# A change to a kernel

A Trainium2 kernel in raw Bass. Each change is traced through the code before it is run; then its result is given, and at the end why.

## The inputs

From the reference program:

~~~python
kernel_name = 'mk_adaln_ffn_d2_seqx_r4_a8d78d'
~~~

The reference program's inputs, by name, type and shape:

~~~text
x: float32 [8, 512, 256]
itok_B_0_3: int32 [8]
itok_B_0_8: int32 [8]
L0_cond_lora_A: float32 [4, 16, 256]
L0_cond_lora_B: float32 [4, 256, 16]
L0_cond_lang_embed: float32 [4, 256]
L0_ffn_clip_x: float32 [1]
L0_ffn_clip_down: float32 [1]
L0_ffn_w_gate: float32 [704, 256]
L0_ffn_w_up: float32 [704, 256]
L0_ffn_w_down: float32 [256, 704]
L1_cond_W1: float32 [10, 256, 64]
L1_cond_b1: float32 [10, 64]
L1_cond_W2: float32 [10, 64, 256]
L1_cond_b2: float32 [10, 256]
L1_cond_gamma: float32 [10, 256]
L1_cond_beta: float32 [10, 256]
L1_ffn_Wr: float32 [256, 9]
L1_ffn_Wg: float32 [9, 256, 704]
L1_ffn_Wu: float32 [9, 256, 704]
L1_ffn_Wd: float32 [9, 704, 256]
~~~

## The kernel

This version passes the check below. Parts that the changes do not touch are left out, as marked.

~~~python
from contextlib import ExitStack
import concourse.bass as bass
from concourse import mybir
P = 128
T = 4096
H = 256
I = 704
NB = 8
E = 9
REG = T + P
TILES = T * 2 // P + E - 1
DUMMY = E * REG
ROWS = DUMMY + P
PAY = 260
EW = 4 * I + 6 * H
# ... lines 16 to 22 left out
AX = mybir.AxisListType.X
# ... lines 24 to 30 left out
class Queues:
# ... lines 32 to 42 left out
    def put(self, eng, name, waits, build, by=1):
        self.wait(eng, [w for w in waits if w is not None])
        if name is None:
            self.lists[eng].append(build)
            return None
        if name not in self.sems:
            self.sems[name] = self.ctx.enter_context(self.nc.semaphore("s_" + name))
            self.count[name] = 0
        self.count[name] += by
        s = self.sems[name]
        self.lists[eng].append(lambda e: build(e).then_inc(s, by))
        return (name, self.count[name])
# ... lines 55 to 61 stand in the diff
        put, dma = q.put, q.dma
        Xs = nc.dram_tensor("rows", (ROWS, PAY), F32, kind="Internal").ap()
        big = ctx.enter_context(nc.sbuf_tensor("big", [P, E * EW], F32))
        small = ctx.enter_context(nc.sbuf_tensor("small", [P, 14000], F32))
        ps = ctx.enter_context(nc.psum_tensor("ps", [P, 8, 512], F32))
        psf = ps[:, :, :].rearrange("p a b -> p (a b)")
        bigf = big[:, :]
        bigh = bigf.bitcast(F16)
        def carve(base, at, shape, dt=F32):
            n = 1
            for s in shape:
                n *= s
            words = n if dt not in (BF16, F16) else (n + 1) // 2
            v = base[:, at[0]:at[0] + words]
            at[0] += words
            if dt != F32:
                v = v.bitcast(dt)
            if dt in (BF16, F16):
                v = v[:, 0:n]
            if len(shape) == 2:
                v = v.rearrange("p (a b) -> p a b", a=shape[0])
            if len(shape) == 3:
                v = v.rearrange("p (a b c) -> p a b c", a=shape[0], b=shape[1])
            return v
        a = [0]
        ident = carve(small, a, [P])
        onesf = carve(small, a, [P])
# ... lines 89 to 104 left out
        ids = carve(small, a, [16], I32)
        cl = carve(small, a, [2])
        sig = carve(small, a, [2])
        sc = carve(small, a, [16])
# ... lines 109 to 116 left out
        WrS = carve(small, a, [2, E])
# ... lines 118 to 127 left out
        xsc = carve(small, a, [8])
        spread = carve(small, a, [P])
        identh = carve(small, a, [P], F16)
        row5 = carve(small, a, [1])
        common = a[0] = a[0] + -a[0] % 8
# ... lines 133 to 139 stand in the diff
        wgT = carve(small, a, [2, 6 * P], BF16)
# ... lines 141 to 151 stand in the diff
        hq = carve(big, a7, [2, 6, 256], BF16)
        x1 = carve(big, a7, [3, 512])
        x1T = carve(big, a7, [2, 2, 256])
        assert a7[0] <= 8 * EW
        xk = carve(small, a, [2, 512])
        hT1 = carve(small, a, [2, 256])
        st6 = carve(small, a, [2, 2, 6])
        mv = carve(small, a, [2, 2, 2])
        vpe = carve(small, a, [2, 2])
# ... lines 161 to 167 stand in the diff
        exd = carve(small, a, [4])
        poh = carve(small, a, [8 * E])
        m1, k1, m2, k2, ws, rws = [carve(small, a, [4]) for _ in range(6)]
        pk = carve(small, a, [8])
        OH = carve(small, a, [2, 36], BF16)
# ... lines 173 to 179 stand in the diff
        GE = carve(small, a, [TILES, E])
        GA = carve(small, a, [TILES, E])
        tt9 = [carve(small, a, [E]) for _ in range(7)]
        t72 = [carve(small, a, [TILES]) for _ in range(3)]
# ... lines 184 to 186 left out
        U = [carve(small, a, [TILES]) for _ in range(3)]
# ... lines 188 to 191 left out
        xsT = [carve(small, a, [4, P], F16) for _ in range(2)]
# ... lines 193 to 224 left out
        k0 = put("pool", "const", [], lambda e: e.memset(ident, 0.0))
# ... lines 226 to 230 left out
        k0 = put("pool", "const", [], lambda e: e.memset(padT, 0.0))
# ... lines 232 to 248 left out
        k0 = put("pool", "const", [k0], lambda e: e.iota(padT[:, 259:260].bitcast(I32), [[0, 1]], base=T,
                 channel_multiplier=1))
        kid = put("pool", "const", [k0], lambda e: e.tensor_copy(identb, ident))
        kidh = put("pool", "const", [], lambda e: e.tensor_copy(identh, ident))
        for z in (wgT, wuT):
            kz = put("dve", "edge", [], lambda e, z=z: e.memset(z[:, :, I:6 * P], 0.0))
        put("dve", "edge", [], lambda e: e.memset(stg[64:128, 5, :], 1.0))
        kedge = put("dve", "edge", [], lambda e: e.memset(stu[64:128, 5, :], 1.0))
        hl = {}
# ... lines 258 to 270 left out
        def half_load(n, eng="sp"):
            k, j = divmod(n, 3)
            v, nm = slot_in(n), f"hp{n}" if n < AHEAD else f"hl{j if k < E - 1 else 3}"
            def load(e):
# ... lines 275 to 277 left out
                s_ = q.sems[nm]
                v3 = v.rearrange("p (c n) -> p c n", c=6)
                e.dma_start(v3[:, 0:5, :], Wd[x_, 0:640].rearrange("a (c p) n -> p (a c) n", p=P)).then_inc(s_, 16)
                e.dma_start(v3[0:64, 5, :], Wd[x_, 640:704].rearrange("a p n -> p (a n)")).then_inc(s_, 16)
                return e.dma_start(v3[64:128, 5, :], Wd[x_, 640:704].rearrange("a p n -> p (a n)"))
            if j == 2:
                if nm not in q.sems:
                    q.sems[nm] = ctx.enter_context(nc.semaphore("s_" + nm))
# ... lines 286 to 295 left out
        def expert(e, eng, k):
            if (eng, k) not in held:
                held[eng, k] = e.value_load(permI[0:1, k:k + 1], min_val=0, max_val=E - 1)
            return held[eng, k]
        def half_sum(n, waits=()):
            m = put("act", "hsum", [hl["in", n], *waits], lambda e: e.activation(
                halves_out(n)[0], slot_in(n), ACT.Square, accum_out=col(wsum, n)))
            hl["sum", n] = put("act", "hsum", [m], lambda e: e.activation(col(wsb, n), col(wsum, n), ACT.Copy))
# ... lines 304 to 310 stand in the diff
            m = put("dve", name, [m], lambda e: e.tensor_scalar(un, un, 2.0 ** -100, 2.0 ** -14, ALU.max, ALU.mult))
            return put("dve", name, [m], lambda e: e.reciprocal(scl, un))
        def half_scale(n):
            un = col(wun, n)
            m = put("dve", "hsc", [hl["top", n]], lambda e: e.tensor_scalar(
                un.bitcast(I32), top(n).bitcast(I32), 1, EXPO, ALU.logical_shift_right, ALU.bitwise_and))
            m = put("dve", "hsc", [m], lambda e: e.tensor_scalar(un, un, 2.0 ** -113, 2.0 ** 49, ALU.max, ALU.mult))
            hl["sc", n] = m = put("dve", "hsc", [m], lambda e: e.reciprocal(col(wsc, n), un))
# ... lines 319 to 323 left out
        def half_lo(n, part=(0, 1)):
# ... lines 325 to 327 left out
            hl["lo" if part[-1] else "lo0", n] = m = put("dve", "hlo", [hl["hi", n]], lambda e: e.scalar_tensor_tensor(
                lo[:, a_:b_], slot_in(n)[:, a_:b_], col(wsc, n), hi[:, a_:b_], ALU.mult, ALU.subtract))
            if n % 3 == 2 and part[-1] == 1:
                hl["lo", n] = put("dve", "hlo", [m], lambda e: e.tensor_copy(lo[64:128, 5 * H:6 * H], hi[64:128, 5 * H:6 * H]))
        def unscale(n):
            k, j = divmod(n, 3)
            src = col(wun if j == 2 else wunx, n)
            t0 = -(-16 * k // 3)
            hl["U", n] = put("dve", "U", [hl["sc", n], hl.get(("x", n)), hl.get(("U", n - 3)), tk["one_of"]], lambda e: e.scalar_tensor_tensor(
# ... lines 337 to 342 stand in the diff
        lx = []
        cdone = [None] * NB
        tdone = [None] * NB
        def load_x(b, waits):
            lx.append(dma("sp", f"xin{b % 2}", waits, lambda e: e.dma_start(
                xin[:, b % 2], xT[:, :, 512 * b:512 * b + 512].rearrange("c p n -> p c n"))))
        lora = []
        def load_lora(b):
            def three(e):
                v = e.value_load(ids[0:1, b:b + 1], min_val=0, max_val=3)
                s = q.sems[f"lora{b}"]
                e.dma_start(AT[:, b:b + 1, :], loraA[bass.ds(v, 1)].rearrange("a p k -> p a k")).then_inc(s, 16)
                e.dma_start(BT[0:16, b:b + 1, :], loraB[bass.ds(v, 1)].rearrange("a r d -> r a d")).then_inc(s, 16)
                return e.dma_start(embS[:, b:b + 1, :], emb[bass.ds(v, 1)].rearrange("a p k -> p a k"))
            q.sems[f"lora{b}"] = ctx.enter_context(nc.semaphore(f"s_lora{b}"))
# ... lines 358 to 370 left out
        lg = load_w("wg", stg, wg)
# ... lines 372 to 374 left out
        lu = load_w("wu", stu, wu)
        project(0)
# ... lines 377 to 382 stand in the diff
        dma("sp", "clip", [], lambda e: e.dma_start(cl[:, 0:1], clips[0].partition_broadcast(P)))
        lcl = dma("sp", "clip", [], lambda e: e.dma_start(cl[:, 1:2], clips[1].partition_broadcast(P)))
        def quant_w(j, st, n, qb, landed, free):
            m = put("dve", "wq", [landed, kedge], lambda e: e.tensor_reduce(swg[:, j, 0:n], st, AX, ALU.max,
# ... lines 387 to 396 left out
        ev = {}
# ... lines 398 to 420 left out
        def expand(b):
# ... lines 422 to 426 left out
            for k in range(2):
                cdone[b] = put("act", "cT", [pc[b], lora[b]], lambda e, b=b, k=k: e.activation(
                    cT[:, b, 512 * k:512 * k + 512], ps[:, 2 + 2 * (b % 2) + k, :], ACT.Identity,
                    bias=embS[:, b, k:k + 1]))
# ... lines 431 to 436 left out
        for i in range(2, NB + 1):
            if i < NB:
                project(i)
            if i == 3:
                quant(2)
            kmx = expand(i - 1)
# ... lines 443 to 458 stand in the diff
            return put("dve", "sc", [m], lambda e: e.reciprocal(sc[:, col + 1:col + 2], sc[:, col:col + 1]))
        kx = scale(0, mx, kmx, 0)
        for j in range(2):
            kcs = put("dve", "cs", [kx], lambda e, j=j: e.tensor_scalar(cs[:, j, :], swg[:, j, :], sc[:, 0:1], None, ALU.mult))
        S = 16
        first_done = [pc[NB - 1], tdone[NB - 1], cdone[NB - 1]]
        tk = {}
        def mk(kind, s):
# ... lines 467 to 480 stand in the diff
            if name not in q.sems:
                q.sems[name] = ctx.enter_context(nc.semaphore("s_" + name))
                q.count[name] = 0
            q.count[name] += 80
            tk["par", b] = dma("sp", name, [*(first_done if b < 3 else []), mk("aff", 2 * b - 5)], params)
        def load_xk(s):
            tk["xk", s] = dma("sp", f"xk{s % 2}", [*(first_done if s < 2 else []), mk("x1T", s - 2)], lambda e: e.dma_start(
# ... lines 488 to 493 left out
        xqd, gu_use = {}, {}
        sil, prod, freeu = {}, {}, {}
        def quant_x(b):
            m = put("act", "xm", [kx, cdone[b]], lambda e: e.activation(cT[:, b, :], cT[:, b, :], ACT.Copy, bias=MAGIC,
                                                                       scale=sc[:, 1:2]))
            m = put("dve", "xq", [m, gu_use.get(b - 2)], lambda e: e.tensor_scalar(
                xq[:, b % 2, :], cT[:, b, :], MAGIC + 127.0, MAGIC, ALU.min, ALU.subtract))
            xqd[b] = put("dve", "xq", [m], lambda e: e.tensor_scalar(xq[:, b % 2, :], xq[:, b % 2, :], -128.0, None,
                                                                     ALU.max))
        quant_x(0)
        kone = put("dve", "one", first_done, lambda e: e.memset(hT1[64:65, :, :], 1.0))
        n = 0
# ... lines 506 to 512 stand in the diff
                                lambda e, j=j, k=k, wT=wT, w=w, s=s, b=b, c=c: e.matmul(
                                    ps[0:w, 4 * j + s, :], wT[:, k, P * c:P * c + w],
                                    xq[:, b % 2, 512 * k:512 * k + 512], start=(k == 0), stop=(k == 1)))
                gu_use[b] = m
                sil[n] = put("act", "sil", [m, kcs, prod.get(n - 4)], lambda e, w=w, s=s, c=c: e.activation(
                    sgb[0:w, s, :], ps[0:w, s, :], ACT.Silu, scale=cs[0:w, 0, c:c + 1]))
# ... lines 519 to 530 left out
                if b == NB - 1 and c == 4:
# ... lines 532 to 534 left out
            for c0, c1, o in ((0, 6, b),) if b < NB - 1 else ((4, 6, NB),):
                khm = put("dve", "hmx", [prod[n - 1], pooled], lambda e, b=b, c0=c0, c1=c1, o=o: e.tensor_reduce(
                    hmx[:, o:o + 1], hB[:, b, c0:c1], AXY, ALU.max, apply_absolute_value=True))
        kh = scale(2, hmx, khm, 1)
        ksd = put("dve", "dg", [kh], lambda e: e.tensor_scalar(SD, swg[:, 2, 0:2], sc[:, 2:3], None, ALU.mult))
        l0 = [kh, gu_use[NB - 1], sil[n - 1]]
        EARLY = 2
        def st_hy(s):
            v = hB[:, s // 2, :, 256 * (s % 2):256 * (s % 2) + 256]
            tk["hy", s] = put("act", "hy", [kh], lambda e: e.activation(v, v, ACT.Copy, bias=MAGIC, scale=sc[:, 3:4]))
            if s >= EARLY:
                tk["hu", s] = put("act", "hy", [tk["hy", s], mk("pd", s - 2), kneg, *l0], lambda e: e.activation(
                    hq[:, s % 2], v, ACT.Relu, bias=negm))
# ... lines 548 to 557 left out
        def st_down(s):
            for k in range(2):
                for c in range(6):
                    w = CW[c]
                    tk["pd", s] = put("pe", "pd", [*l0, mk("hq", s), mk("x1T", s - 2)], lambda e, k=k, c=c, w=w: e.matmul(
                        ps[:, s % 2, 256 * k:256 * k + 256], wdT[0:w, c, P * k:P * k + P], hq[0:w, s % 2, c, :],
                        start=(c == 0), stop=(c == 5)))
        def st_x1T(s):
            for k in range(2):
# ... lines 567 to 582 stand in the diff
                out[256 * s:256 * s + 256, :].rearrange("(t p) n -> p t n", p=P), v.rearrange("p (t n) -> p t n", t=2)))
        def st_hd(s):
            b = s // 2
            for k in range(2):
                tk["hd", s] = put("pe", "hd", [mk("x1T", s), mk("par", b), mk("relu", s - 1)], lambda e, k=k: e.matmul(
                    ps[0:64, 3, 0:256], W1S[:, b % 3, 64 * k:64 * k + 64], x1T[:, s % 2, k, :],
                    start=(k == 0), stop=(k == 1)))
        def st_relu(s):
            b = s // 2
            tk["relu", s] = put("act", "relu", [tk["hd", s], mk("par", b), mk("ad", s - 2)], lambda e: e.activation(
                hT1[0:64, s % 2, :], ps[0:64, 3, 0:256], ACT.Relu, bias=b1S[0:64, b % 3, :]))
# ... lines 594 to 607 stand in the diff
            tk["rstd", s] = put("pool", "rstd", [m, mk("aff", s - 2)], lambda e: e.tensor_tensor(
                rstd[:, r, :], vpe[:, r, :], mhalf, ALU.pow))
            tk["id", s] = put("pool", "id", [*scattered_rows(b - 4)], lambda e: e.iota(
# ... lines 611 to 617 stand in the diff
            for t in range(2):
                tk["aff", s] = put("dve", "aff", [tk["rstd", s], tk["g", s], tk["bsc", b]], lambda e, t=t: e.scalar_tensor_tensor(
                    pv[:, t, 0:H], pv[:, t, 0:H], rstd[:, r, t:t + 1], bS[:, b % 3, :], ALU.mult, ALU.add))
# ... lines 621 to 644 stand in the diff
            return put("dve", name, waits, lambda e: e.tensor_tensor(o, i0, i1, op))
        def red(name, waits, o, i0, op):
# ... lines 647 to 664 stand in the diff
            m = tt("rt", [m], Eq, L2, bc(m2), ALU.is_equal)
            m = tt("rt", [m], Eq, Eq, D4, ALU.mult)
            m = red("rt", [m], k2, Eq, ALU.max)
            mo2 = tt("rt", [m], oh2, D4, bc(k2), ALU.is_equal)
            o3 = OH[:, b % 2, :].rearrange("p (t n) -> p t n", t=4)
            tk["oh", b] = tt("rt", [mo2, mk("rk", b - 2)], o3, oh1, oh2, ALU.add)
        def st_rank(b):
            oh = OH[:, b % 2, :]
# ... lines 673 to 679 stand in the diff
            tk["place", b] = tt("rt", [tk["rk", b], k0, mk("route", b - 1)], pos,
                                ps[:, 6, 128:164].rearrange("p (t n) -> p t n", t=4),
                                base.rearrange("p (a n) -> p a n", a=1).to_broadcast([P, 4, E]), ALU.add)
            tk["pos", b] = tt("rt", [tk["place", b]], base, ps[:, 6, 192:201], base, ALU.add)
        def st_route2(b):
            pv = pay[b % 4]
# ... lines 686 to 694 left out
            tk["route", b] = put("dve", "rt", [m4], lambda e: e.tensor_copy(pv[:, :, 258], pk[:, 0:4]))
        def st_scatter(b, half):
            for t in range(2 * half, 2 * half + 2):
                for k in range(2):
                    tk["sc", b, t] = dma("pool", f"sc{b % 4}{t}", [tk["route", b], tk["aff", 2 * b + half], tk["id", 2 * b + half]], lambda e, t=t, k=k:
                        e.indirect_dma_start(out=Xs[:, :], out_offset=bass.IndirectOffsetOnAxis(
                            ap=posI[b % 4][:, k, t:t + 1], axis=0), in_=pay[b % 4][:, t, :], in_offset=None))
                scattered.append(tk["sc", b, t])
        scattered = []
        kgb = None
        for r, v in enumerate((gam, bet)):
            kgb = dma("sp", "gb", l0, lambda e, r=r, v=v: e.dma_start(gb[0:80, r, :], v.rearrange("a (u n) -> (a u) n", n=32)))
# ... lines 707 to 717 stand in the diff
                "p (n a) -> p n a", a=1).to_broadcast([P, E, E])
        def st_perm():
            m = tt("pm", [tk["pos", 5]], key, base, RB, ALU.subtract)
            m = put("dve", "pm", [m], lambda e: e.scalar_tensor_tensor(key, key, 16.0, D4[:, 0, :], ALU.mult, ALU.add))
            m = tt("pm", [m], cmp9, bc9(key, True), bc9(key, False), ALU.is_gt)
            m = red("pm", [m], key, cmp9, ALU.add)
# ... lines 724 to 727 left out
        def st_first():
            m = put("dve", "pm", [tk["perm"]], lambda e: e.tensor_scalar(row5, perm[:, 0:1], float(REG), None, ALU.mult))
            m = put("dve", "pm", [m], lambda e: e.tensor_scalar(rowF[:, 0:SOLO], io72[:, 0:SOLO], 128.0, row5, ALU.mult, ALU.add))
            put("dve", "pm", [m], lambda e: e.tensor_copy(rowI[:, 0:SOLO], rowF[:, 0:SOLO]))
            tk["first"] = put("dve", "pm", [m], lambda e: e.tensor_scalar(slotF[:, 0:SOLO], rowF[:, 0:SOLO], pcol, None, ALU.add))
        def cond(i):
# ... lines 734 to 758 stand in the diff
                scale_beta(i // 2 - 1)
            if 0 <= rb < NB:
# ... lines 761 to 770 stand in the diff
                load_xk(i)
            at(2, st_xst)
            scattered.clear()
            b = (i - 5) // 2 + 3
            if i >= 5 and i % 2 == 1 and 3 <= b < NB:
                load_l1(b)
        last = NB - 1
        cnt, nt, cum, step9, one9, tmp, nts = tt9
        e72, r72, d72 = t72
        c72 = cum.rearrange("p (a n) -> p a n", a=1).to_broadcast([P, TILES, E])
        a72 = step9.rearrange("p (a n) -> p a n", a=1).to_broadcast([P, TILES, E])
# ... lines 782 to 788 stand in the diff
            m1_ = put("dve", "tb", [], lambda e: e.memset(one9, 1.0))
            m = put("dve", "tb", [m], lambda e: e.tensor_scalar(tmp, cnt, 1.0 / 128, 127.0 / 256, ALU.mult, ALU.add))
            m = put("dve", "tb", [m], lambda e: e.tensor_scalar(nt, tmp, MAGIC, MAGIC, ALU.add, ALU.subtract))
            mp = tt("tb", [tk["perm"]], step9, perm[:, 1:E + 1], perm[:, 0:E], ALU.subtract)
            m = tt("tb", [m], srt9, hot9, bc9(nt, True), ALU.mult)
            m = red("tb", [m], nts, srt9, ALU.add)
# ... lines 795 to 820 left out
        def pads():
            tk["pads"] = []
            for e_ in range(E):
                def padded(e, e_=e_):
                    v = e.value_load(baseI[0:1, e_:e_ + 1], min_val=0, max_val=DUMMY - P)
                    return e.dma_start(Xs[bass.ds(v, P), :], padT)
# ... lines 827 to 833 stand in the diff
        def load_rows(t):
            def rows(e):
                v = e.value_load(rowI[0:1, t:t + 1], min_val=0, max_val=DUMMY)
                return e.dma_start(xs_(t), Xs[bass.ds(v, P), :])
            if t < SOLO:
                lb = 4 if t == 0 else 5
                ready = [tk["first"], tk["hq", S - 1], tk["pd", S - 1]] + [m for b in range(lb - 3, lb + 1) for m in scattered_rows(b)]
            else:
                ready = [tk["rowI"], *tk["rows"]] + ([mk("xlo", t - 5), mk("wc", t - 5)] if t >= SOLO + 5 else [])
            tk["xs", t] = dma("sp", f"xs{t % 5}", ready, rows)
        def x_hi(t):
            tk["xhi", t] = put("act", "xhi", [mk("xs", t), mk("xp", t - 2)], lambda e: e.activation(
                xh_(t)[:, 0, :], xs_(t)[:, 0:H], ACT.Copy))
        def x_lo(t):
            tk["xlo", t] = put("dve", "xlo", [mk("xhi", t), mk("xp", t - 2)], lambda e: e.tensor_tensor(
                xh_(t)[:, 1, :], xs_(t)[:, 0:H], xh_(t)[:, 0, :], ALU.subtract))
# ... lines 850 to 856 stand in the diff
                xsT_(t), psx[:, 0:4 * P].rearrange("p (k n) -> p k n", k=4)))
        off = {}
        def converted(t, j):
            return [hl[w, 3 * k + j] for k in range(E) if -(-16 * k // 3) <= t for w in ("hi", "lo")]
        def proj(t, j, free):
            def first(e):
                off[t] = e.value_load(offI[0:1, t:t + 1], min_val=0, max_val=(E - 1) * 2 * EW)
# ... lines 864 to 870 stand in the diff
                        ps[:, 2 * j + h, 0:352], xsT_(t)[:, 2 * xp + k, :],
                        bigh[:, bass.ds((off[t] if o is None else o) + wp * EW + (2 * j + k) * I + 352 * h, 352)], start=(n == 0), stop=(n == 5)))
            tk[("gate", "up")[j], t] = m
        def unscaled(t, j):
            return [hl["U", 3 * k + j] for k in range(E) if -(-16 * k // 3) <= t] if t >= SOLO else [hl["sc", j], hl.get(("x", j))]
# ... lines 876 to 907 left out
        def side(t):
            x_, w_ = xs_(t), wt_(t)
            put("pool", "wc", [tk["xs", t], mk("add", t - 9)], lambda e: e.tensor_copy(tok_(t), x_[:, 259:260].bitcast(I32)))
            m = put("pool", "wc", [mk("yw", t - 9), tk["first"] if t < SOLO else tk["slotF"]], lambda e: e.tensor_scalar(
                w_[:, 0:1], x_[:, 258:259], slotF[:, t:t + 1], 1.0, ALU.is_equal, ALU.subtract))
            put("pool", "wc", [m], lambda e: e.tensor_scalar(w_[:, 1:2], w_[:, 0:1], x_[:, 257:258], None, ALU.mult))
            tk["wc", t] = put("pool", "wc", [m], lambda e: e.tensor_scalar(w_[:, 2:3], w_[:, 0:1], 1.0, x_[:, 256:257], ALU.add, ALU.mult))
        def weigh(t):
# ... lines 916 to 922 stand in the diff
            if t >= SOLO:
                put("pool", None, [tk["turnI"], mk("add", t - 2)], lambda e: after_turn(e, t))
            tk["add", t] = dma("pool", f"add{t % 2}", [tk["yw", t], *stored, *(tk["pads"] if t >= SOLO else [mk("add", t - 2)])], lambda e: e.indirect_dma_start(
                out=out[:, :], out_offset=bass.IndirectOffsetOnAxis(ap=tok_(t), axis=0),
                in_=yw_(t), in_offset=None, compute_op=ALU.add))
        def after_turn(e, t):
            name, value = tk["add", t - 1]
            v = e.value_load(turnI[0:1, t:t + 1], min_val=0, max_val=E + 1)
            with e.If_ne(e.to_reg(v), 0):
# ... lines 932 to 942 stand in the diff
        half_sum(2)
        half_scale(1)
        half_hi(1)
# ... lines 946 to 952 stand in the diff
        half_lo(1)
        x_lo(0)
        turn_rows(0)
        evac_rows(0)
# ... lines 957 to 963 stand in the diff
        side(0)
        side(1)
# ... lines 966 to 968 left out
        split = {n for n in begin if n < 3 * E - 3}
# ... lines 970 to 1019 left out
        q.wait("sp", [tk["add", TILES - 1], tk["add", TILES - 2], *stored, *tk["pads"]])
        block = ctx.enter_context(nc.Block())
        @block.sync
        def _(e):
# ... lines 1024 to 1026 left out
        def _(e):
# ... lines 1028 to 1030 left out
        def _(e):
# ... lines 1032 to 1034 left out
        def _(e):
# ... lines 1036 to 1038 left out
        def _(e):
            for f in q.lists["pool"]:
                f(e)
def kernel(x, itok_B_0_3, itok_B_0_8, L0_cond_lora_A, L0_cond_lora_B, L0_cond_lang_embed, L0_ffn_clip_x,
           L0_ffn_clip_down, L0_ffn_w_gate, L0_ffn_w_up, L0_ffn_w_down, L1_cond_W1, L1_cond_b1, L1_cond_W2,
           L1_cond_b2, L1_cond_gamma, L1_cond_beta, L1_ffn_Wr, L1_ffn_Wg, L1_ffn_Wu, L1_ffn_Wd):
    import numpy as np
# ... lines 1046 to 1048 left out
    def split(a, k):
        a = np.asarray(a)
        lead, n = a.shape[:-2], a.shape[-1]
# ... lines 1052 to 1058 stand in the diff
        "loraA": split(np.swapaxes(np.asarray(L0_cond_lora_A), 1, 2), 2),
        "loraB": np.swapaxes(np.asarray(L0_cond_lora_B), 1, 2),
        "emb": split(np.asarray(L0_cond_lang_embed).reshape(4, 256, 1), 2),
        "clip_x": np.asarray(L0_ffn_clip_x),
        "clip_down": np.asarray(L0_ffn_clip_down),
        "wg": np.asarray(L0_ffn_w_gate),
        "wu": np.asarray(L0_ffn_w_up),
# ... lines 1066 to 1088 left out
~~~

## The check

Each version is built for the chip and then run in the instruction-level simulator with its race detector on. The run must end, and the outputs must be finite and agree with the reference within bounds. A version can fail by a data race, a semaphore race, a deadlock, NaN or inf, wrong values, a read of memory that it has not written, or a refusal by the build. The simulator fills memory that was never written with NaN and refuses most reads of bytes that still belong to an earlier tile.

## Change 1, to the kernel above

~~~diff
--- before.py
+++ after.py
@@ -55,7 +55,7 @@
     def dma(self, eng, name, waits, build):
         return self.put(eng, name, waits, build, 16)
 def build_program(nc, xT, id0, id1, loraA, loraB, emb, clips, wg, wu, wd, W1, b1, W2, b2, gam, bet,
-                  Wr, Wg, Wu, Wd, out):
+                  LT, Wr, Wg, Wu, Wd, out):
     ctx = ExitStack()
     with ctx:
         q = Queues(nc, ctx)
@@ -133,7 +133,7 @@
         a = [common]
         xin = carve(small, a, [2, 2, 512])
         AT = carve(small, a, [NB, 32])
-        BT = carve(small, a, [NB, H])
+        BT = carve(big, [1400], [NB, H])
         embS = carve(small, a, [NB, 2])
         tT = carve(small, a, [2, 512])
         xq = carve(small, a, [2, 1024], BF16)
@@ -141,11 +141,12 @@
         wuT = carve(small, a, [2, 6 * P], BF16)
         sgb = carve(small, a, [4, 512])
         ub = carve(small, a, [2, 512])
+        stages_end = a[0]
         assert a[0] <= 14000, a
         a = [common]
         W1S = carve(small, a, [3, P])
         b1S = carve(small, a, [3, 1])
-        W2S = carve(small, a, [3, H])
+        W2S = carve(small, a, [3, 2 * (P + E)])
         gS = carve(small, a, [3, H])
         bS = carve(small, a, [3, H])
         a7 = [7 * EW]
@@ -161,7 +162,6 @@
         rstd = carve(small, a, [2, 2])
         pay_at = a[0]
         pay = [carve(small, a, [4, PAY]) for _ in range(4)]
-        lnT = carve(small, a, [2, 512])
         Lg, Eq, L2, pos = [carve(small, a, [4, E]) for _ in range(4)]
         ohF = carve(small, a, [8 * E])
         df = carve(small, a, [4])
@@ -173,7 +173,15 @@
         posI = [carve(small, a, [2, 4], I32) for _ in range(4)]
         gb = carve(small, a, [2, 32])
         cmp9, hot9 = [carve(small, a, [E, E]) for _ in range(2)]
+        a[0] = max(a[0], stages_end)
+        TG = carve(small, a, [NB, P + 2 * E])
+        bWr = carve(small, a, [NB * E])
+        W2G = carve(small, a, [NB * E])
         assert a[0] <= 14000, a
+        al = [0]
+        LTs = carve(big, al, [NB, 134])
+        GT, BW = [carve(big, al, [NB, 2, E]) for _ in range(2)]
+        assert al[0] <= 1400
         a = [common]
         ag = [common]
         hTE = [carve(small, ag, [11, P], F16) for _ in range(2)]
@@ -304,7 +312,7 @@
         def top(n):
             return ps[:, 7 if n < 3 else 5, 0:1]
         def half_top(n):
-            hl["top", n] = put("pe", "htopp", [hl["sum", n], hl.get(("sc", n - 1)), tk["lnT", S - 1] if n == 3 else None], lambda e: e.matmul(
+            hl["top", n] = put("pe", "htopp", [hl["sum", n], hl.get(("sc", n - 1)), tk["lgt", S - 2 if n == 0 else S - 1] if n in (0, 3) else None], lambda e: e.matmul(
                 top(n), onesb, col(wsb, n), start=True, stop=True))
         def pow2(name, waits, top, un, scl):
             m = put("dve", name, waits, lambda e: e.tensor_scalar(un.bitcast(I32), top.bitcast(I32), EXPO, None, ALU.bitwise_and))
@@ -337,6 +345,13 @@
                 U[j][:, t0:TILES], one_of[:, t0:TILES, k], src, U[j][:, t0:TILES], ALU.mult, ALU.add))
         dma("sp", "ids", [], lambda e: e.dma_start(ids[0:1, 0:8], id0))
         lid = dma("sp", "ids", [], lambda e: e.dma_start(ids[0:1, 8:16], id1))
+        for b in range(NB):
+            def across(e, b=b):
+                v = e.value_load(ids[0:1, 8 + b:9 + b], min_val=0, max_val=9)
+                return e.dma_start(LTs[:, b:b + 1, :], LT[bass.ds(v, 1)].rearrange("a p k -> p a k"))
+            llt = dma("pool", "lt", [lid], across)
+        kti = put("pool", "const", [k0], lambda e: e.tensor_copy(
+            TG[:, :, E:E + P], ident.rearrange("p (a n) -> p a n", a=1).to_broadcast([P, NB, P])))
         def load_w(name, dst, src):
             dma("sp", name, [], lambda e: e.dma_start(dst[:, 0:5, :], src[0:640].rearrange("(c p) h -> p c h", p=P)))
             return dma("sp", name, [], lambda e: e.dma_start(dst[0:64, 5, :], src[640:704]))
@@ -377,6 +392,7 @@
         load_lora(2)
         project(1)
         load_lora(3)
+        lwr = dma("sp", "wr", [], lambda e: e.dma_start(WrS, Wr))
         ld = dma("sp", "wd", [], lambda e: e.dma_start(std, wd.rearrange("(c p) i -> p c i", p=P)))
         for b in range(4, NB):
             load_lora(b)
@@ -443,16 +459,38 @@
             if i <= 3:
                 turn(i - 1)
             if i == NB:
-                lwr = dma("sp", "wr", [], lambda e: e.dma_start(WrS, Wr))
                 lpad = dma("sp", "pad", [k0], lambda e: e.dma_start(out[T:T + P, :], padT[:, 0:H]))
                 lpad = dma("sp", "pad", [k0], lambda e: e.dma_start(Xs[DUMMY:DUMMY + P, :], padT))
         ev = ev[2]
+        def gate_cols(k):
+            return TG[:, :, 0:E] if k else TG[:, :, E + P:E + P + E]
+        def per_batch(v):
+            return v.rearrange("p (b n) -> p b n", b=NB)
+        for k in range(2):
+            wr_ = WrS[:, k:k + 1, :].to_broadcast([P, NB, E])
+            for to, at_ in ((GT, 130), (BW, 132)):
+                kgt = put("dve", "rg", [lwr, llt], lambda e, to=to, at_=at_, k=k, wr_=wr_: e.tensor_tensor(
+                    to[:, :, k, :], wr_, LTs[:, :, at_ + k:at_ + k + 1].to_broadcast([P, NB, E]), ALU.mult))
+        for to, bank in ((GT, 6), (BW, 7)):
+            for k in range(2):
+                kcol = put("pe", "rgp", [kgt, ev, k0], lambda e, to=to, bank=bank, k=k: e.matmul(
+                    per_batch(ps[:, bank, 0:NB * E]), onesf, to[:, :, k, :], start=(k == 0), stop=(k == 1)))
+        for k in range(2):
+            kg = put("dve", "rg", [kcol], lambda e, k=k: e.scalar_tensor_tensor(
+                gate_cols(k), per_batch(ps[:, 6, 0:NB * E]), -1.0 / H, GT[:, :, k, :], ALU.mult, ALU.add))
+        kbw = put("dve", "rg", [kcol], lambda e: e.tensor_copy(bWr, ps[:, 7, 0:NB * E]))
+        for b in range(NB):
+            for k in range(2):
+                kw2 = put("pe", "rgp", [kg, kti], lambda e, b=b, k=k: e.matmul(
+                    ps[0:65, 6, P + E * b:P + E * b + E], LTs[:, b, 65 * k:65 * k + 65], gate_cols(k)[:, b, :],
+                    start=(k == 0), stop=(k == 1)))
+        kw2g = put("act", "w2g", [kw2], lambda e: e.activation(W2G[0:65, :], ps[0:65, 6, P:P + NB * E], ACT.Copy))
         ksig = put("act", "sig", [lcl], lambda e: e.activation(sig, cl, ACT.Sigmoid))
         put("act", "table", [k0], lambda e: e.activation(first_silu[:, 0:1], pcol, ACT.Silu))
         def scale(col, parts, mark, n):
             m = put("dve", "sc", [mark], lambda e: e.tensor_reduce(sc[:, col:col + 1], parts, AX, ALU.max))
             m = put("dve", "sc", [m, kid], lambda e: e.tensor_scalar(spread, ident, sc[:, col:col + 1], None, ALU.mult))
-            m = put("pe", "par", [m, k0, ev], lambda e: e.matmul(ps[:, 7, 0:P], onesf, spread, start=True, stop=True))
+            m = put("pe", "par", [m, k0, ev, kbw], lambda e: e.matmul(ps[:, 7, 0:P], onesf, spread, start=True, stop=True))
             m = put("dve", "sc", [m], lambda e: e.tensor_reduce(sc[:, col + 1:col + 2], ps[:, 7, 0:P], AX, ALU.max))
             m = put("dve", "sc", [m, ksig], lambda e: e.tensor_scalar(sc[:, col:col + 1], sc[:, col + 1:col + 2],
                                                                     sig[:, n:n + 1], 1.0 / 127.0, ALU.mult, ALU.mult))
@@ -467,14 +505,18 @@
             return tk[kind, s] if s >= 0 else None
         def scattered_rows(b):
             return [tk["sc", b, t] for t in range(4)] if b >= 0 else []
+        def channels(v):
+            return v.rearrange("p (a n) -> p a n", a=2)[:, :, 0:P]
+        def halves(v):
+            return v.rearrange("p (a n) -> p a n", a=2)
         def load_l1(b):
             def params(e):
                 v = e.value_load(ids[0:1, 8 + b:9 + b], min_val=0, max_val=9)
                 r, s_ = b % 3, q.sems[f"par{b % 3}"]
                 e.dma_start(W1S[:, r:r + 1, :], W1[bass.ds(v, 1)].rearrange("a p k -> p a k")).then_inc(s_, 16)
                 e.dma_start(b1S[0:64, r:r + 1, :], b1[bass.ds(v, 1)].rearrange("a p k -> p a k")).then_inc(s_, 16)
-                e.dma_start(W2S[0:64, r:r + 1, :], W2[bass.ds(v, 1)].rearrange("a p k -> p a k")).then_inc(s_, 16)
-                e.dma_start(W2S[64:65, r, :], b2[bass.ds(v, 1)]).then_inc(s_, 16)
+                e.dma_start(channels(W2S[0:64, r, :]), W2[bass.ds(v, 1)].rearrange("a p (c k) -> p (a c) k", c=2)).then_inc(s_, 16)
+                e.dma_start(channels(W2S[64:65, r, :]), b2[bass.ds(v, 1)].rearrange("a (c k) -> a c k", c=2)).then_inc(s_, 16)
                 e.dma_start(gS[:, r, :], gam[bass.ds(v, 1)].partition_broadcast(P)).then_inc(s_, 16)
                 return e.dma_start(bS[:, r, :], bet[bass.ds(v, 1)].partition_broadcast(P))
             name = f"par{b % 3}"
@@ -506,7 +548,7 @@
         for b in range(NB):
             for c in range(6):
                 w, s = P, n % 4
-                first = [kz, cdone[NB - 1], ev, tdone[NB - 1], xqd[b]]
+                first = [kz, cdone[NB - 1], ev, tdone[NB - 1], xqd[b], kw2g]
                 for j, wT in enumerate((wgT, wuT)):
                     for k in range(2):
                         m = put("pe", "gu", [*first, (sil if j == 0 else freeu).get(n - 4)],
@@ -567,16 +609,25 @@
                 tk["x1T", s] = put("dve", "x1T", [mk("pd", s), ksd, mk("xk", s), mk("hd", s - 2)], lambda e, k=k: e.scalar_tensor_tensor(
                     x1T[:, s % 2, k, :], ps[:, s % 2, 256 * k:256 * k + 256], SD[:, k:k + 1],
                     xk[:, s % 2, 256 * k:256 * k + 256], ALU.mult, ALU.add))
-        def psY(s):
-            return ps[:, 2 + 2 * (s % 2), :]
+        def psY(s, t):
+            return ps[:, (4 + t) if s % 2 else (2 + 5 * t), :]
+        def psL(s, t):
+            return psY(s, t)[:, P:P + E]
+        def psC(s, t):
+            return channels(psY(s, t)[:, 0:2 * (P + E)])
         def st_px(s):
+            b = s // 2
             for t in range(2):
                 for k in range(2):
-                    tk["px", s] = put("pe", "px", [tk["x1T", s], mk("g", s - 2)], lambda e, t=t, k=k: e.matmul(
-                        psY(s)[:, 256 * t + P * k:256 * t + P * k + P], x1T[:, s % 2, k, P * t:P * t + P], ident,
-                        start=(t == 0 and k == 0), stop=True, skip_group_check=True))
+                    tk["px", s] = put("pe", "px", [tk["x1T", s], mk("lgt", s - 2), kg, kti, tk["xun"]], lambda e, t=t, k=k: e.matmul(
+                        psY(s, t)[:, P * k:P * k + P + E], x1T[:, s % 2, k, P * t:P * t + P],
+                        TG[:, b, 0:P + E] if k else TG[:, b, E:2 * E + P],
+                        start=(k == 0), stop=True, skip_group_check=True))
         def st_x1(s):
-            tk["x1", s] = put("act", "x1", [mk("px", s), mk("xst", s - 3)], lambda e: e.activation(x1[:, s % 3, :], psY(s), ACT.Copy))
+            both = ps[:, 4:6, 0:2 * (P + E)] if s % 2 else ps[:, 2:8:5, 0:2 * (P + E)]
+            tk["x1", s] = put("act", "x1", [mk("px", s), mk("xst", s - 3)], lambda e: e.activation(
+                x1[:, s % 3, :].rearrange("p (t a n) -> p t a n", t=2, a=2),
+                both.rearrange("p t (a n) -> p t a n", a=2)[:, :, :, 0:P], ACT.Copy))
         def st_xst(s):
             v = x1[:, s % 3, :]
             tk["xst", s] = dma("sp", f"xst{s % 3}", [tk["x1", s]], lambda e: e.dma_start(
@@ -594,14 +645,14 @@
         def st_ad(s):
             b = s // 2
             for t in range(2):
-                tk["ad", s] = put("pe", "ad", [tk["relu", s], tk["x1", s], kone, mk("par", b)], lambda e, t=t: e.matmul(
-                    psY(s)[:, 256 * t:256 * t + 256], hT1[0:65, s % 2, P * t:P * t + P], W2S[0:65, b % 3, :],
+                tk["ad", s] = put("pe", "ad", [tk["relu", s], tk["x1", s], kone, mk("par", b), tk["w2s", b]], lambda e, t=t: e.matmul(
+                    psY(s, t)[:, 0:H + E], hT1[0:65, s % 2, P * t:P * t + P], W2S[0:65, b % 3, 0:H + E],
                     start=False, stop=True, skip_group_check=True))
         def st_ln(s):
             b, r = s // 2, s % 2
             pv = pay[b % 4][:, 2 * r:2 * r + 2, :]
             for t in range(2):
-                m = put("dve", "bn", [tk["ad", s], mk("g", s - 2)], lambda e, t=t: e.bn_stats(st6[:, r, t, :], psY(s)[:, 256 * t:256 * t + 256]))
+                m = put("dve", "bn", [tk["ad", s], mk("g", s - 2)], lambda e, t=t: e.bn_stats(st6[:, r, t, :], psC(s, t)))
             for t in range(2):
                 m2 = put("dve", "bn", [m], lambda e, t=t: e.bn_aggr(mv[:, r, t, :], st6[:, r, t, :]))
             m = put("dve", "bn", [m2, tk["xun"], mk("rstd", s - 2)], lambda e: e.tensor_scalar(vpe[:, r, :], mv[:, r, :, 1], 1e-5, xsc[:, 5:6], ALU.add, ALU.mult))
@@ -611,7 +662,7 @@
                 pv[:, :, 259:260].bitcast(I32), [[P, 2], [0, 1]], base=256 * s, channel_multiplier=1))
             for t in range(2):
                 tk["g", s] = put("dve", "g", [m2, mk("par", b), *scattered_rows(b - 4)], lambda e, t=t: e.scalar_tensor_tensor(
-                    pv[:, t, 0:H], psY(s)[:, 256 * t:256 * t + 256], mv[:, r, t, 0:1], gS[:, b % 3, :], ALU.subtract, ALU.mult))
+                    halves(pv[:, t, 0:H]), psC(s, t), mv[:, r, t, 0:1], halves(gS[:, b % 3, :]), ALU.subtract, ALU.mult))
         def st_aff(s):
             b, r = s // 2, s % 2
             pv = pay[b % 4][:, 2 * r:2 * r + 2, :]
@@ -621,24 +672,14 @@
         def scale_beta(b):
             v = bS[:, b % 3, :]
             tk["bsc", b] = put("act", "bsc", [tk["par", b], tk["xun"]], lambda e: e.activation(v, v, ACT.Copy, scale=xsc[:, 3:4]))
-        def st_pl(s):
-            b, r = s // 2, s % 2
-            pv = pay[b % 4][:, 2 * r:2 * r + 2, :]
-            for t in range(2):
-                for k in range(2):
-                    m = put("pe", "pl", [tk["aff", s], mk("lnT", s - 1)], lambda e, t=t, k=k: e.transpose(
-                        ps[:, 5, 256 * k + P * t:256 * k + P * t + P], pv[:, t, P * k:P * k + P], ident))
-            tk["pl", s] = m
-        def st_lnT(s):
-            tk["lnT", s] = put("act", "lnT", [mk("pl", s), mk("lg", s - 2)], lambda e: e.activation(lnT[:, s % 2, :], ps[:, 5, :], ACT.Copy))
         def st_logit(s):
             b, r = s // 2, s % 2
             for t in range(2):
-                o = 16 * (2 * r + t)
-                for k in range(2):
-                    tk["lg", s] = put("pe", "lg", [tk["lnT", s], lwr, mk("L", b - 1), mk("pos", b - 1) if r else None], lambda e, t=t, k=k, o=o: e.matmul(
-                        ps[:, 6, o:o + E], lnT[:, r, 256 * k + P * t:256 * k + P * t + P], WrS[:, k, :],
-                        start=(k == 0), stop=(k == 1)))
+                tk["lgt", s] = put("dve", "lgt", [tk["rstd", s], kbws, mk("L2", b - 1)], lambda e, t=t: e.scalar_tensor_tensor(
+                    Lg[:, 2 * r + t, :], psL(s, t), rstd[:, r, t:t + 1], bWr[:, E * b:E * b + E], ALU.mult, ALU.add))
+        def adapter_gate(b):
+            tk["w2s", b] = put("act", "w2s", [tk["par", b], kw2g, mk("ad", 2 * b - 5)], lambda e: e.activation(
+                W2S[0:65, b % 3, P:P + E], W2G[0:65, E * b:E * b + E], ACT.Copy))
         def bc(v):
             return v.rearrange("p (t a) -> p t a", a=1).to_broadcast([P, 4, E])
         def tt(name, waits, o, i0, i1, op):
@@ -647,18 +688,13 @@
             return put("dve", name, waits, lambda e: e.tensor_reduce(o, i0, AX, op))
         oh1, oh2 = [ohF[:, 36 * k:36 * k + 36].rearrange("p (t n) -> p t n", t=4) for k in range(2)]
         posIf = [v.rearrange("p k t -> p (k t)") for v in posI]
-        def st_L(b):
-            lv = ps[:, 6, 0:64].rearrange("p (t n) -> p t n", t=4)[:, :, 0:E]
-            tk["L", b] = put("dve", "rt", [tk["lg", 2 * b + 1], mk("route", b - 1), mk("ex", b - 1)], lambda e:
-                             e.tensor_copy(Lg, lv))
         def st_route(b):
-            m = tk["L", b]
-            m = mm = red("rt", [m], m1, Lg, ALU.max)
+            m = mm = red("rt", [tk["lgt", 2 * b + 1]], m1, Lg, ALU.max)
             m = tt("rt", [m], Eq, Lg, bc(m1), ALU.is_equal)
             m = tt("rt", [m], Eq, Eq, D4, ALU.mult)
             m = red("rt", [m], k1, Eq, ALU.max)
             m = tt("rt", [m], oh1, D4, bc(k1), ALU.is_equal)
-            m = put("dve", "rt", [m], lambda e: e.scalar_tensor_tensor(L2, oh1, -3.0e38, Lg, ALU.mult, ALU.add))
+            m = tk["L2", b] = put("dve", "rt", [m], lambda e: e.scalar_tensor_tensor(L2, oh1, -3.0e38, Lg, ALU.mult, ALU.add))
             m = red("rt", [m], m2, L2, ALU.max)
             md = tt("rt", [m, mk("ex", b - 1)], df, m2, m1, ALU.subtract)
             tk["ex", b] = put("act", "ex", [md, mk("route", b - 1)], lambda e: e.activation(exd, df, ACT.Exp, scale=xsc[:, 4:5]))
@@ -673,7 +709,7 @@
             for t in range(5):
                 o = 9 * t if t < 4 else 64
                 for u in range(min(t + 1, 4)):
-                    tk["rk", b] = put("pe", "rk", [tk["oh", b], mk("pos", b - 1)], lambda e, t=t, u=u, o=o: e.matmul(
+                    tk["rk", b] = put("pe", "rk", [tk["oh", b], mk("pos", b - 1), tk["xun"]], lambda e, t=t, u=u, o=o: e.matmul(
                         ps[:, 6, 128 + o:128 + o + 9], tri if u == t else onesb, oh[:, 9 * u:9 * u + 9],
                         start=(u == 0), stop=(u == min(t, 3))))
         def st_pos(b):
@@ -707,11 +743,12 @@
         m = put("dve", "xb", [kgb], lambda e: e.tensor_reduce(xsc[0:80, 0:2], gb[0:80], AX, ALU.max, apply_absolute_value=True))
         m = put("dve", "xb", [m], lambda e: e.scalar_tensor_tensor(xsc[0:80, 2:3], xsc[0:80, 0:1], 16.0, xsc[0:80, 1:2], ALU.mult, ALU.max))
         m = put("dve", "xb", [m], lambda e: e.tensor_scalar(spread[0:80, 0:80], ident[0:80, 0:80], xsc[0:80, 2:3], None, ALU.mult))
-        m = put("pe", "xbp", [m, *l0], lambda e: e.matmul(ps[:, 7, 0:80], onesf[0:80, :], spread[0:80, 0:80], start=True, stop=True))
-        m = put("dve", "xb", [m], lambda e: e.tensor_reduce(xsc[:, 6:7], ps[:, 7, 0:80], AX, ALU.max))
+        m = put("pe", "xbp", [m, *l0], lambda e: e.matmul(ps[:, 6, 0:80], onesf[0:80, :], spread[0:80, 0:80], start=True, stop=True))
+        m = put("dve", "xb", [m], lambda e: e.tensor_reduce(xsc[:, 6:7], ps[:, 6, 0:80], AX, ALU.max))
         m = put("dve", "xb", [m], lambda e: e.tensor_scalar(xsc[:, 4:5].bitcast(I32), xsc[:, 6:7].bitcast(I32), EXPO, None, ALU.bitwise_and))
         m = put("dve", "xb", [m], lambda e: e.tensor_scalar(xsc[:, 4:5], xsc[:, 4:5], 2.0 ** -60, 2.0 ** -13, ALU.max, ALU.mult))
-        put("dve", "xb", [m], lambda e: e.reciprocal(xsc[:, 3:4], xsc[:, 4:5]))
+        m3 = put("dve", "xb", [m], lambda e: e.reciprocal(xsc[:, 3:4], xsc[:, 4:5]))
+        kbws = put("dve", "xb", [kbw, m3], lambda e: e.tensor_scalar(bWr, bWr, xsc[:, 3:4], None, ALU.mult))
         tk["xun"] = put("dve", "xb", [m], lambda e: e.tensor_tensor(xsc[:, 5:6], xsc[:, 4:5], xsc[:, 4:5], ALU.mult))
         def bc9(v, inner):
             return v.rearrange("p (a n) -> p a n", a=1).to_broadcast([P, E, E]) if inner else v.rearrange(
@@ -734,25 +771,25 @@
             def at(lag, f):
                 if 0 <= i - lag < S:
                     f(i - lag)
-            rb, odd = divmod(i - 6, 2)
+            rb, odd = divmod(i - 5, 2)
             for b in range(NB - 1):
                 for half in range(2):
-                    if i == 2 * b + 8 + half:
+                    if i == 2 * b + 7 + half:
                         st_scatter(b, half)
+            at(4, st_logit)
             at(4, st_aff)
             at(2, st_x1T)
             at(1, st_hq)
-            if 0 <= rb < NB:
-                (st_pos if odd else st_L)(rb)
-            at(4, st_pl)
+            if 0 <= rb < NB and odd:
+                st_pos(rb)
             at(2, st_px)
             at(2, st_hd)
-            at(4, st_lnT)
             at(2, st_x1)
             at(2, st_relu)
             at(1, st_down)
             at(2, st_ad)
-            at(4, st_logit)
+            if i % 2 == 1 and i < 2 * NB:
+                adapter_gate(i // 2)
             at(0, st_hy)
             at(3, st_ln)
             if i % 2 == 0 and 2 <= i < 2 * NB + 2:
@@ -761,10 +798,10 @@
                 (st_route2 if odd else st_route)(rb)
                 if not odd:
                     st_rank(rb)
-            if i == 17:
+            if i == 16:
                 st_perm()
                 st_first()
-            if i == 2 * NB + 5:
+            if i == 2 * NB + 4:
                 st_scatter(NB - 1, 0)
                 st_scatter(NB - 1, 1)
             if 2 <= i < S:
@@ -782,7 +819,7 @@
         i72 = io72.rearrange("p (t a) -> p t a", a=1).to_broadcast([P, TILES, E])
         rest = slice(SOLO, TILES)
         def table_counts():
-            cond_done = [tk["route", last], tk["lg", S - 1], tk["rk", last], tk["ex", last], tk["lnT", S - 1],
+            cond_done = [tk["route", last], tk["lgt", S - 1], tk["rk", last], tk["ex", last],
                          tk["aff", S - 1], tk["ad", S - 1]]
             m = tt("tb", cond_done, cnt, base, RB, ALU.subtract)
             tk["baseI"] = put("dve", "tb", [], lambda e: e.tensor_copy(baseI, base))
@@ -827,7 +864,7 @@
                 tk["pads"].append(dma("sp", f"pad{e_ % 2}", [tk["baseI"]], padded))
             tk["pads"] = [lpad, *tk["pads"][-2:]]
             tk["rows"] = [*tk["pads"], *scattered_rows(last), *scattered_rows(last - 1), *scattered_rows(last - 2), *scattered_rows(last - 3)]
-        for i in range(18):
+        for i in range(17):
             cond(i)
         xs_, xh_, xsT_, hid_, hh_, hTE_ = early(xse, xs), early(xhe, xh), early(xsTe, xsT), early(hide, hid), early(hhe, hh), early(hTEe, hTE)
         yw_, wt_, tok_, hc_of = early(yw_e, yw), early(wte, wt), early(toke, tok), early(hce, hc)
@@ -850,7 +887,7 @@
         psx = ps[:, 4, :].bitcast(F16)
         def turn_rows(t):
             for k in range(4):
-                tk["xp", t] = put("pe", "xp", [mk("xlo", t), mk("xhi", t), kidh, mk("xsT", t - 1), tk["g", S - 1]], lambda e, k=k: e.transpose(
+                tk["xp", t] = put("pe", "xp", [mk("xlo", t), mk("xhi", t), kidh, mk("xsT", t - 1), tk["lgt", S - 1]], lambda e, k=k: e.transpose(
                     psx[:, P * k:P * k + P], xh_(t)[:, k // 2, P * (k % 2):P * (k % 2) + P], identh))
         def evac_rows(t):
             tk["xsT", t] = put("dve", "xsT", [mk("xp", t), mk("up", t - 2)], lambda e: e.tensor_copy(
@@ -864,7 +901,7 @@
             if j == 0 and t >= SOLO:
                 put("pe", None, [tk["offI"]], first)
             o = 0 if t < SOLO else None
-            start = [tk["x1T", S - 1], tk["g", S - 2], tk["relu", S - 1]] if t == 0 else []
+            start = [tk["x1T", S - 1], tk["lgt", S - 2], tk["relu", S - 1]] if t == 0 else []
             for h in range(2):
                 for n, (k, xp, wp) in enumerate([(k, *c) for k in range(2) for c in ((0, 0), (0, 1), (1, 0))]):
                     m = put("pe", ("gate", "up")[j], [tk["xsT", t], free, *start, *converted(t, j)], lambda e, h=h, k=k, xp=xp, wp=wp, n=n: e.matmul(
@@ -916,7 +953,6 @@
             w_ = wt_(t)
             tk["w", t] = put("pool", "w", [tk["wc", t], mk("hsc2", t)], lambda e: e.tensor_scalar(
                 w_[:, 3:4], w_[:, 2:3], w_[:, 1:2], hc_of(t)[:, 1:2], ALU.subtract, ALU.mult))
-        stored = [tk["xst", s] for s in range(S - 3, S)]
         def finish(t):
             tk["yw", t] = put("dve", "yw", [mk("w", t), tk["dn", t], mk("add", t - 3), *unscaled(t, 2)], lambda e: e.tensor_scalar(
                 yw_(t), ps[:, 7, 0:H], wt_(t)[:, 3:4], factor(t, 2), ALU.mult, ALU.mult))
@@ -932,11 +968,12 @@
                 e.wait_ge(q.sems[name], value)
         for n in range(AHEAD):
             half_load(n)
-        cond(18)
+        cond(17)
+        stored = [tk["xst", s] for s in range(S - 3, S)]
         for n in range(2):
             half_sum(n, [tk["hq", S - 1]])
+        cond(18)
         half_top(0)
-        cond(19)
         half_scale(0)
         half_hi(0)
         half_top(1)
@@ -946,7 +983,7 @@
         half_top(2)
         load_rows(0)
         half_lo(0)
-        cond(20)
+        cond(19)
         half_scale(2)
         half_hi(2)
         x_hi(0)
@@ -957,7 +994,7 @@
         for t in range(1, SOLO):
             load_rows(t)
         half_lo(2)
-        cond(21)
+        cond(20)
         put("act", "table", [tk["ex", last]], lambda e: e.activation(first_silu[:, 1:2], pcol, ACT.Silu))
         x_hi(1)
         x_lo(1)
@@ -1052,7 +1089,11 @@
         a = a.reshape(*lead, k, 128, n)
         return np.ascontiguousarray(np.swapaxes(a, -3, -2)).reshape(*lead, 128, k * n)
     xf = np.asarray(x).reshape(4096, 256)
+    w2b = np.concatenate([np.asarray(L1_cond_W2), np.asarray(L1_cond_b2)[:, None, :]], axis=1)
+    across = [np.swapaxes(w2b, 1, 2), np.asarray(L1_cond_gamma)[:, :, None], np.asarray(L1_cond_beta)[:, :, None]]
+    across = [split(a, 2) for a in across]
     ins = {
+        "LT": np.concatenate(across, axis=2),
         "xT": np.ascontiguousarray(xf.T).reshape(2, 128, 4096),
         "id0": np.asarray(itok_B_0_3).reshape(1, 8),
         "id1": np.asarray(itok_B_0_8).reshape(1, 8),
~~~

### Trace

1. Hunks in order.
- `build_program` gains `LT`. `BT` moves to `big` at word 1400. `stages_end` is recorded.
- `W2S` becomes 3 x 274 words. `lnT` is dropped.
- `TG`, `bWr` and `W2G` go into `small` past both layouts. `LTs`, `GT` and `BW` go at `big` word 0.
- `half_top` waits on `lgt`. LT loads run on the pool queue (sem `lt`), then `kti`. `lwr` moves earlier.
- A gate precompute uses banks 6 and 7, and `scale` also waits `kbw`. Parameter DMAs fill W2S through `channels`. `gu` also waits `kw2g`.
- `psY(s, t)` now names banks 2/7 (even s) and 4/5 (odd s). px, x1, ad, bn and g are rewritten.
- pl, lnT, lg and L are removed; `lgt` and `adapter_gate` are added.
- xbp moves to bank 6 and `kbws` is new. The cond schedule is one step shorter. Tile-phase waits, `stored` and the host table change.

2. Host table. `w2b` is [10,65,256], swapped to [10,256,65] and split to [10,128,130]. Gamma and beta give 2 columns each, 134 in all. This matches `LTs` [NB,134], offsets `65 * k`, 130 and 132. How `ins` reaches `build_program` is left out. The call does not change in the diff, so it must be generic. `clips` groups two inputs, which suggests names rather than dict order.

3. Space. `LTs` 1072 + `GT` 144 + `BW` 144 = 1360, under 1400, and BT ends at 3448. The stage layout loses 2048 words and gains 8*146 + 72 + 72 = 1312. The printed stage carves sum to about 8976 without BT, so the old 14000 limit puts `common` at 2976 or less. The printed L1 carves come to about 9100, so the larger layout plus 1312 stays near 13400. What else occupies low `big` is in omitted lines. Expert weights are loaded through the sp queue behind a DMA that waits `l0`, which follows `kw2g`.

4. Gate precompute. LT loads are eight pool DMAs, and `llt` waits for all 128 counts. The Trainium skill says only the full increment means the data landed, and that is what is waited for. `GT` = Wr*gamma. `kcol` multiplies by ones over both k, giving the channel sum in bank 6, columns 0..71; BW goes to bank 7. `kg` forms -sum/H + GT, which is the centred weight. Each scalar_tensor_tensor has a single PSUM input. `kw2` waits the last `kg`, so PE does not write bank 6 during the DVE read, and `kbw` reads only bank 7. `scale` waits `kbw` and gu waits `kw2g`. `kcol` waits `ev`; the banks of `project` and `turn` are left out.

5. kw2 flags: each b has start at k=0 and accumulation at k=1. The groups run one after another, so clearing the bank's bits harms no open group. Output [65,9] per b ends at column 200. `W2G[0:65]` takes all 72 columns.

6. px layout. TG row: 0..8 gate k=1, 9..136 ident, 137..145 gate k=0. k=0 reads TG 9..145 into columns 0..136. k=1 reads TG 0..136 into 128..264 without start: 128..136 have set bits and accumulate, 137..264 have clear bits and overwrite. `channels` picks 0..127 and 137..264. The ident part comes from `kti`, waited by px. Correct.

7. ad reads W2S 0:265. Channel columns 0..127 and 137..264 come from the par DMAs, and 128..136 from `adapter_gate`. For b=3: load at the end of cond(5), gate at cond(7), first ad (s=6) at cond(8). The gate's WAR wait is `ad` 1, the last user of slot 0. For b=0: gate at cond(1), ad at cond(2). Row 64, the bias, is included in `W2G[0:65]`.

8. Is a bank reused before `g` has read it? px(s) waits `lgt`(s-2), not `g`. `g`(s-2) was queued on DVE at cond(s+1), `lgt`(s-2) at cond(s+2). The skill calls the DVE queue strict FIFO, so the later completion covers the earlier read. The ACT read x1(s-2) precedes ad(s-2), hence bn. Bank 3 stays with hd, 0/1 with pd, 6 with rk.

9. Bank 6 handover: xbp waits `l0`; its reader precedes `xun`, and rk waits `tk["xun"]`. Bank 7: `scale(2)` reads it before `kh`, inside `l0`, and px waits x1T, thus pd. Closed.

10. `st_x1` for even s reads `ps[:, 2:8:5, ...]`, which is banks 2 and 7 with three free dims. Exact footprints do not touch bank 3 or 6. A coarse hull in the detector could, but nothing printed suggests one.

11. `bn_stats` now takes [P,2,128] strided for six outputs. The element count is 256 as before. Whether the builder accepts a three-dimensional input here is not shown, and the Trainium skill does not say. This stays a residual risk.

12. Algebra: rstd carries 1/u, since vpe is multiplied by u squared. `kbws` scales bWr by `xsc[:, 3:4]` = 1/u and waits m3. Lg = rstd*psL + bWr/u is the old scale, and exp applies u again. lgt waits `kbws` and rstd. The rounding change is of fp32 size.

13. Schedule, b=0: lgt(0) at cond(4), lgt(1) at cond(5), then route(0) and rank; pos and route2 at cond(6); scatter at cond(7), (8). Middle b=5: pos at cond(16), before `st_perm` in the same call; its scatters are at 17, 18. Last b=7: lgt(15) and route at 19, route2 at 20, then the final scatters. The calls run 0..16, 17, 18, 19, 20. lgt overwriting Lg waits L2(b-1), made one step earlier. No queue wait points forward.

14. Tail. `stored` needs xst 15, made in cond(17). `half_top(0)` needs lgt 14 (bank 7), made in cond(18). `half_top(3)` needs lgt 15 (bank 5). proj t=0 waits lgt 14 for bank 2. `turn_rows(0)` waits lgt 15 for bank 4, after cond(19). load_rows(0) needs scatters of b=4 at 15 and 16. `half_load` now precedes cond(17); its waits are left out, but the perm it needs is set in cond(16).

15. Weighing: no fault follows from the printed lines. The riskiest new access is the px write over a bank whose `g` read is covered through `lgt`; strict DVE order with `mk("lgt", s - 2)` closes it. Residual risks are the strided `bn_stats`, the omitted `big` layout and the early-buffer aliases. A pass is expected.

Verdict before the run: it passes the check (chance of passing: 77 in 100).

### Result

The version failed with a data race.

~~~text
RaceCondition: Single-core race (core 0)
WRITE(small) without proper synchronization with prior op WRITE(small) that updates s_xk1 to 16, but this WRITE only waited on s_xk1 >= 0. The prior op is SDMA packets on HWDGE queue of SP (qSPDynamicHW) engines 0,1,2,3,4,5,6,7,8,9,10,11,12,13,14,15 (#63 on engine 0).
Prior Instruction I-325 :  SP DMACopy out=[dt.float32@small_set+5713:[[14000, 128], [256, 2], [1, 256]]] in=[dt.float32@in_xT_set+256:[[4096, 128], [524288, 2], [1, 256]]] queue=qSPDynamicHW mode=Copy oob_is_err=True cce_op=AluOpType.bypass single_packet=False ant_dge_precooked=True  update:S[s_xk1]+=16
Current Instruction I-20470 : DVE TensorScalarPtr wait:S[s_xm]>=1 out=[dt.bfloat16@small_set+11600:[[28000, 128], [1, 1024]]] in=[dt.float32@big_set+24576:[[39168, 128], [1, 1024]], 12583039, 12582912] op0=AluOpType.min reverse0=False op1=AluOpType.subtract reverse1=False apply_transpose=False is_tensor_scalar_addr=False is_scalar_tensor_tensor=False is_tensor_tensor_scan=False negate_second_output=False  update:S[s_xq]++1
~~~

## Trying a fix

`s_xk1` marks the `xk` slot 1 load: words 5713 to 6224 of `small`. The DVE write starts at bf16 offset 11600, word 5800, and after `s_xm` 1 it is `quant_x(0)` filling `xq` slot 0. Counting back gives `common` = 2456. Moving `BT` to `big` lowered `xq` by 2048 words, to 5800..6823. The second layout puts `xk` at 5201..6224 and `hT1` at 6225..6736. `load_xk` for s < 2 and `kone` wait only `first_done`, which precedes the gate/up work that still uses `xq`. Thus the load races with `xq`, and `quant_x(1)` would also overwrite the ones in `hT1`. Starting `xq` and the gate/up buffers after it at or past 6737 clears both `xk` and `hT1`. Later waits on the prefetches would defer them behind `l0`; a 944-word gap before `xq` restores the separation directly.

~~~diff
--- before.py
+++ after.py
@@ -137,4 +137,6 @@
         embS = carve(small, a, [NB, 2])
         tT = carve(small, a, [2, 512])
+        a[0] += 944
+        gu_at = a[0]
         xq = carve(small, a, [2, 1024], BF16)
         wgT = carve(small, a, [2, 6 * P], BF16)
@@ -157,4 +159,5 @@
         xk = carve(small, a, [2, 512])
         hT1 = carve(small, a, [2, 256])
+        assert a[0] <= gu_at
         st6 = carve(small, a, [2, 2, 6])
         mv = carve(small, a, [2, 2, 2])
~~~

`xq` moves to 6744, past `hT1`'s end at 6737, and the weights, `sgb` and `ub` follow it. `stages_end` becomes 12376; with 1312 words for `TG`, `bWr` and `W2G` the total is 13688, under 14000. The second layout keeps its addresses, and its later buffers follow `l0`. The remaining risks are left-out tile-phase buffers that may alias the moved `TG` or `bWr`, and a later fault hidden behind this one. Chance of passing: 77 in 100.

The patched version passed the check.

The pass confirms that moving the gate/up buffers past `hT1` ends the reported overlap; the patched version was not run on a chip. It cures the fault and adds no wait. The prefetches and `kone` keep their early place beside the gate/up stage. The gap is 944 words, and 312 of 14000 are left. The same gap mends `kone`, though no run tested that hazard alone. The new `assert` guards the boundary.

## Why change 1 failed

The deciding rule is from the code: a write to an alias must be ordered after the old buffer's last use, here by a wait. Before the change, `xk` and `hT1` lay wholly within `BT`, 4760..6807, dead once `first_done` held. A chip would be harmed: nothing orders the first pair, and later `quant_x` writes to slot 0 (b = 2, 4, 6) precede `l0`, which `x1T` 1 needs, so its residual is overwritten.

The trace in hindsight. Step 3 went wrong. It says `BT` moves and then only totals words: "the larger layout plus 1312 stays near 13400". It never laid the two `a = [common]` layouts over each other. The offsets of `xq` and `xk` from `common`, 3344 and 2745, are both sums of printed carves, so the overlap holds whatever `common` is; `first_done` beside `quant_x` shows the missing order.

No step visited `kone` either. It was queued after `quant_x(0)`, and its ones would overwrite part of `xq` on partition 64, besides being lost themselves to `quant_x(1)` before `st_ad` needs them. No run showed this pair.

Step 15's "no fault follows from the printed lines" is false for the same reason. The PSUM layout that step 15 ranked riskiest is not in the message, and it stands unchanged in the patched version, which passed.

To carry over. When a buffer is removed, moved or resized in one of two layouts that share an origin, recompute every later offset in both and check, for each new overlap, that the wait used (`first_done` here) covers the last use of the buffer now underneath, not only that the total fits.
